# A change to a kernel

A Trainium2 kernel in raw Bass. Each change is traced through the code before it is run; then its result is given, and at the end why.

## The inputs

The reference program's inputs, by name, type and shape:

~~~text
x: float32 [8, 100, 256]
ctx_1024: float32 [8, 361, 256]
mask_Bx1x1xS2_bk0: bool [8, 1, 1, 361]
L0_xattn_Wq: float32 [256, 256]
L0_xattn_Wk: float32 [256, 256]
L0_xattn_Wv: float32 [256, 256]
L0_xattn_Wo: float32 [256, 256]
L0_xattn_rel_bias: float32 [16, 32]
L0_ffn_w_gate: float32 [768, 256]
L0_ffn_w_up: float32 [768, 256]
L0_ffn_w_down: float32 [256, 768]
~~~

## The kernel

This version passes the check below. Parts that the changes do not touch are left out, as marked.

~~~python
from contextlib import ExitStack
import numpy as np
import concourse.bass as bass
from concourse import mybir
ALU = mybir.AluOpType
ACT = mybir.ActivationFunctionType
AX = mybir.AxisListType
F32 = mybir.dt.float32
F32R = mybir.dt.float32r
BF16 = mybir.dt.bfloat16
I16 = mybir.dt.int16
U16 = mybir.dt.uint16
U8 = mybir.dt.uint8
RMAX = bass.bass_isa.ReduceOp.max
P = 128
B, TQ, TK, DM = 8, 100, 361, 256
H, DK = 16, 16
GH = 4
NG = H // GH
NI = B * NG
NH = NI * GH
KC = DM // P
NT = 3
KT = (TK + NT - 1) // NT
TKE = TK + TK % 2
TKP = NT * KT
HW = 4 * DK
PW = 2 * (HW + DK)
NTOK = B * TQ
HALF = NTOK // 2
FF = 768
FC = FF // P
WBLK = 32
NBLK = FC * DM // WBLK
NREL = TQ + TK - 1
NBUCKET = 32
MASKED = float(2.0 ** 100)
LN_EPS = 1e-5
PRODUCTS = [(0, 0), (0, 1), (1, 0)]
ACT_QMAX = 32767.0
W_QMAX = 7.0
MIN_SCALE = 1e-12
UBITS = 65536.0
ROUND = 1.5 * 2.0 ** 23
FAR_FROM = [8, 12, 16, 23, 32, 46, 64, 91]
def bucket_of(rel):
    dist = abs(rel)
    bucket = dist if dist < 8 else 7 + sum(dist >= d for d in FAR_FROM)
    return bucket + (NBUCKET // 2 if rel > 0 else 0)
def build(nc, x, ctxT, mask, wqT, wkT, wvT, woT, relT, w_gate, w_up, w_down, onehot, hmask, ident, out):
    rel_row = nc.dram_tensor("rel_row", [H, NREL], F32, kind="Internal")
    with ExitStack() as ctx:
        def sb(name, shape, dt=F32):
            return ctx.enter_context(nc.sbuf_tensor(name, shape, dt))
        def sem(name):
            return ctx.enter_context(nc.semaphore(name))
        bank = [ctx.enter_context(nc.psum_tensor(f"bank{n}", [P, 512], F32)) for n in range(8)]
# ... lines 58 to 60 left out
        region_ffw = sb("region_ffw", [P, 3 * FC * DM])
        region_w = sb("region_w", [P, 3 * KC * DM])
# ... lines 63 to 66 left out
        x_sb = sb("x_sb", [TQ, B, DM])
# ... lines 68 to 70 left out
        ident_sb = sb("ident_sb", [P, P])
# ... lines 72 to 77 left out
        ffw = region_ffw[:].rearrange("p (m n) -> p m n", m=3)
# ... lines 79 to 81 left out
        xn = region_x[0:TQ, :].rearrange("p (b d) -> p b d", b=B)
# ... lines 83 to 93 left out
        attnT = region_xT[:].rearrange("p (s n) -> p s n", s=NI // 2)
        stats = sb("stats", [TQ, B, 6])
        mv = sb("mv", [TQ, B, 2])
        veps = sb("veps", [TQ, B])
        rstd = sb("rstd", [TQ, B])
# ... lines 99 to 102 left out
        part = sb("part", [P, 5, 2 * FC])
        amax = sb("amax", [P, 5])
        gmax = sb("gmax", [P, 5])
        scl = sb("scl", [P, 5, 4])
        unit = sb("unit", [P, 2])
        wT = region_k[:, 0:6 * FC * DM].rearrange("p (m s n) -> p m s n", m=3, s=2)
        xq = region_q[:, 0:2 * KC * NTOK].rearrange("p (s k n) -> p s k n", s=2, k=KC)
        oq = [t[:, 0:FC * NTOK].rearrange("p (k n) -> p k n", k=FC) for t in (region_q, region_k)]
        gate, up = (t[:, 0:FC * NTOK].rearrange("p (c n) -> p c n", c=FC) for t in (region_ctx, region_bias))
        g_int, u_int = (region_v[:, m * FC * NTOK // 2:(m + 1) * FC * NTOK // 2].bitcast(I16).rearrange("p (c n) -> p c n", c=FC)
                        for m in range(2))
        s_int = region_ffw[:, 0:FC * NTOK // 2].bitcast(U16).rearrange("p (c n) -> p c n", c=FC)
        x_int = region_ffw[:, FC * NTOK // 2:(FC + KC) * NTOK // 2].bitcast(I16).rearrange("p (c n) -> p c n", c=KC)
# ... lines 116 to 118 left out
        dve_step, pool_step = sem("dve_step"), sem("pool_step")
        ln_var, ln_rstd, xn_done = sem("ln_var"), sem("ln_rstd"), sem("xn_done")
# ... lines 121 to 126 left out
        pt_ready = sem("pt_ready")
        o_ready, rsum_done, attn_done = sem("o_ready"), sem("rsum_done"), sem("attn_done")
        tail_pe, tail_act, tail_dve = sem("tail_pe"), sem("tail_act"), sem("tail_dve")
        amax_ready, gmax_ready, scale_ready = sem("amax_ready"), sem("gmax_ready"), sem("scale_ready")
        sig_ready, sint_ready = sem("sig_ready"), sem("sint_ready")
        XT_BEFORE, Q_BEFORE = 3, 4
        def of_batch(b):
            return [("k", b, m) for m in range(KC)] + [("v", b, t) for t in range(NT)]
# ... lines 135 to 141 left out
        def on_dve(n):
            return jobs[n][0] in ("q", "k")
        def dve_after(n):
            return sum(on_dve(m) for m in range(n + 1))
# ... lines 146 to 155 left out
        P_WO, P_XT, P_GU = 9 + B // 2, 9 + B, 9 + B + 4 * FC
        A_GU = 9 + B // 2
        T_RES = 9 + B // 2
        T_XT = T_RES + 1
        T_O = T_XT + 1
        T_OUT = T_O
        FILLS = 7
        SCALES_AFTER, ROUND_AFTER = (2, 3, 4), (4, 5, 6)
        block = ctx.enter_context(nc.Block())
        @block.sync
        def _(sp):
            sp.dma_start(onehot_sb[:], onehot).then_inc(loaded["const"], 16)
            sp.dma_start(rel_sb[:], relT).then_inc(loaded["const"], 16)
            sp.dma_start(wk_sb, wkT.rearrange("(c p) m -> p c m", p=P)).then_inc(loaded["wk"], 16)
            for b in range(B):
                sp.dma_start(ctxT_sb[:, b], ctxT[:, b]).then_inc(ctx_loaded[b], 16)
            sp.wait_ge(act_evac, first_job["rel"] + 1)
            sp.dma_start(rel_row.ap(), relrow_sb[:]).then_inc(relrow_stored, 16)
            sp.wait_ge(relrow_stored, 16)
            window = bass.AP(rel_row, 0, [[1, TQ], [NREL, H], [1, TK]])
            sp.dma_start(bias_sb[:], window).then_inc(bias_loaded, 16)
            for c in range(B // 2):
                sp.wait_ge(tail_dve, T_OUT + c + 1)
                sp.dma_start(out[:, 2 * c:2 * c + 2, :], x_sb[:, 2 * c:2 * c + 2, :]).then_inc(out_stored, 16)
            sp.wait_ge(out_stored, 16 * (B // 2))
        @block.gpsimd
        def _(pool):
            steps = [0]
            def link(ins):
                steps[0] += 1
                ins.then_inc(pool_step, 1)
                pool.wait_ge(pool_step, steps[0])
            pool.dma_start(mask_u8, mask.rearrange("b n -> (b n)").partition_broadcast(TQ)).then_inc(loaded["mask"], 16)
            nc.gpsimd.memset(mhalf[:], -0.5).then_inc(fill_done, 1)
            nc.gpsimd.memset(kst[:, :, TK:].bitcast(F32), 0.0).then_inc(fill_done, 1)
            nc.gpsimd.memset(amax[:], 0.0).then_inc(fill_done, 1)
            def rsqrt_of_var(n):
                pool.wait_ge(ln_var, n)
                link(nc.gpsimd.tensor_scalar(veps[:], mv[:, :, 1], LN_EPS, None, ALU.add))
                nc.gpsimd.tensor_tensor(rstd[:], veps[:], mhalf[:], ALU.pow).then_inc(ln_rstd, 1)
            rsqrt_of_var(1)
            pool.wait_ge(loaded["mask"], 16)
            nc.gpsimd.tensor_scalar(mask_add[:].rearrange("p b n -> p (b n)"), mask_u8, -1.0, MASKED,
                                    ALU.add, ALU.mult).then_inc(mask_done, 1)
            def prepare(b, g, i):
                u = g % 2
                pool.wait_ge(loaded["const"], 64)
                if not (isinstance(i, int) and i < 2):
                    pool.wait_ge(scores_ready, i * GH - GH)
                nc.gpsimd.tensor_tensor(
                    qm[:, u, 0], qh[:, bass.ds(i, 1), :].bitcast(F32).to_broadcast([P, GH, TQ]),
                    hmask_sb[:].unsqueeze(2).to_broadcast([P, GH, TQ]), ALU.mult).then_inc(qm_high, 1)
                pool.wait_ge(mask_done, 1)
                if not (isinstance(i, int) and i < 2):
                    pool.wait_ge(z_done, i * GH - GH)
                nc.gpsimd.tensor_tensor(
                    mbias[:, u], bias_sb[:, g * GH:(g + 1) * GH, :],
                    mask_add[:, bass.ds(b, 1), :].to_broadcast([TQ, GH, TK]), ALU.add).then_inc(bias_ready, 1)
            def blocks(m):
                return ffw[:, m, :].rearrange("p (n k) -> p n k", k=WBLK)
            for m in range(3):
                pool.wait_ge(winv_done, m + 1)
                nc.gpsimd.tensor_tensor(blocks(m), blocks(m), winv[:, m, :].unsqueeze(2).to_broadcast([P, NBLK, WBLK]),
                                        ALU.mult).then_inc(wdiv_done, 1)
            for m in range(3):
                pool.wait_ge(wround_done, m + 1)
                nc.gpsimd.tensor_tensor(blocks(m), blocks(m), wscale[:, m, :].unsqueeze(2).to_broadcast([P, NBLK, WBLK]),
                                        ALU.mult).then_inc(ffw_done, 1)
            pool.wait_ge(job_done, last_job["xT"] + 1)
            pairs = v_st[:].rearrange("p u t a w -> p (u t a) w")
            for at, n, value in ((0, 2 * DK, 0.0), (2 * DK, DK, 1.0), (3 * DK, HW, 0.0), (HW + 3 * DK, DK, 1.0)):
                nc.gpsimd.memset(pairs[:, :, at:at + n], value).then_inc(fill_done, 1)
            pool.wait_ge(act_evac, last_job["q"] + 1)
            pool.wait_ge(dve_evac, dve_after(last_job["q"]))
            pool.wait_ge(bias_loaded, 16)
            pool.wait_ge(job_done, half_used)
            for g in range(NG):
                prepare(0, g, g)
            with nc.gpsimd.Fori(1, B) as b:
                for g in range(NG):
                    prepare(b, g, b * NG + g)
            rsqrt_of_var(2)
            for n in range(5):
                pool.wait_ge(amax_ready, n + 1)
                nc.gpsimd.partition_all_reduce(gmax[:, n:n + 1], amax[:, n:n + 1], P, RMAX).then_inc(gmax_ready, 1)
        @block.tensor
        def _(pe):
# ... lines 243 to 291 left out
            def weigh(p, j):
                i = p * 2 + j // GH
                u, pair, second = j // GH, j % GH // 2, j % 2
                o = bank[6 + u][pair * HW:(pair + 1) * HW, 0:TQ]
                pe.wait_ge(pt_ready, p * 8 + j + 1)
                if j % GH == 0:
                    pe.wait_ge(v_ready, i + 1)
                    if not (isinstance(i, int) and i < 2):
                        pe.wait_ge(attn_done, i - 1)
                for t in range(NT):
                    mm = nc.tensor.matmul(o, v_st[:, u, t, pair, second * HW:(second + 1) * HW],
                                          pT[:, j % 4, t * TQ:(t + 1) * TQ],
                                          start=(not second and t == 0), stop=(bool(second) and t == NT - 1))
                mm.then_inc(o_ready, 1)
            def two_steps(p, last):
                static = isinstance(p, int)
                for j in range(8):
                    if not (last and j + 3 >= 8):
                        m = p * 8 + (j + 3)
                        jj = (j + 3) % 8
                        scores(None, jj, m, p * 2 + (j + 3) // GH, static and m < 4)
                    n = p * 8 + j
                    bk = bank[4 + j % 2]
                    pe.wait_ge(prob_ready, n + 1)
                    if not (static and n < 2):
                        pe.wait_ge(pt_ready, n - 1)
                    for t in range(NT):
                        mm = nc.tensor.transpose(bk[0:KT, t * TQ:(t + 1) * TQ], prob[:, j % 4, t * KT:(t + 1) * KT],
                                                 ident_sb[0:TQ, 0:TQ])
                    mm.then_inc(t_ready, 1)
                    if j > 0:
                        weigh(p, j - 1)
                    elif not (static and p == 0):
                        weigh(p - 1, 7)
# ... lines 326 to 334 left out
            pe.wait_ge(ffw_done, 3)
            pe.wait_ge(z_done, NH)
            pe.wait_ge(pt_ready, NH)
            pe.wait_ge(attn_done, NI)
            for r in range(9):
                m, c = r // 3, r % 3
                if r >= 8:
                    pe.wait_ge(tail_dve, r - 7)
                for j in range(4):
                    t = 4 * c + j
                    at = (t % FC) * DM + (t // FC) * P if m < 2 else (t % KC) * FF + (t // KC) * P
                    mm = nc.tensor.transpose(bank[r % 8][:, j * P:(j + 1) * P], ffw[:, m, at:at + P], ident_sb[:])
                mm.then_inc(tail_pe, 1)
            pe.wait_ge(loaded["wo"], 16)
            pe.wait_ge(tail_dve, 9)
            for c in range(B // 2):
                for j in range(2):
                    for k in range(KC):
                        mm = nc.tensor.matmul(bank[4 + c][0:TQ, j * DM:(j + 1) * DM], attnT[:, (2 * c + j) * KC + k, :],
                                              wo_sb[:, k, :], start=(k == 0), stop=(k == KC - 1))
                mm.then_inc(tail_pe, 1)
            for c in range(B // 2):
                pe.wait_ge(xn_done, B // 2 + c + 1)
# ... lines 358 to 361 left out
                mm.then_inc(tail_pe, 1)
            pe.wait_ge(tail_dve, T_XT)
            for r in range(4 * FC):
                m, fc, hf = r // (2 * FC), r // 2 % FC, r % 2
                pe.wait_ge(tail_act, A_GU + max(r - 7, 0))
# ... lines 367 to 371 left out
                mm.then_inc(tail_pe, 1)
            pe.wait_ge(tail_act, A_GU + 4 * FC)
            for c in range(B // 2):
                pe.wait_ge(tail_dve, T_O)
                for j in range(2):
                    for k in range(FC):
                        for ws, xs in PRODUCTS:
                            mm = nc.tensor.matmul(bank[c][0:TQ, j * DM:(j + 1) * DM], oq[xs][:, k, (2 * c + j) * TQ:(2 * c + j + 1) * TQ],
                                                  wT[:, 2, ws, k * DM:(k + 1) * DM], start=(k == 0 and (ws, xs) == PRODUCTS[0]),
                                                  stop=(k == FC - 1 and (ws, xs) == PRODUCTS[-1]))
                mm.then_inc(tail_pe, 1)
        @block.scalar
        def _(act):
            act.dma_start(x_sb[:], x).then_inc(loaded["x"], 16)
            act.dma_start(ident_sb[:], ident).then_inc(loaded["const"], 16)
            act.dma_start(hmask_sb[:], hmask).then_inc(loaded["const"], 16)
            act.dma_start(wv_sb[:], wvT.rearrange("(c p) m -> p c m", p=P)).then_inc(loaded["wv"], 16)
            act.dma_start(wq_sb, wqT.rearrange("(c p) g m -> p c g m", p=P)).then_inc(loaded["wq"], 16)
            act.dma_start(ffw[:, 0, :].rearrange("p (c i) -> p c i", c=FC),
                          w_gate.rearrange("(c p) i -> p c i", p=P)).then_inc(loaded["ffw"], 16)
# ... lines 392 to 426 left out
            def two_steps(p, last):
                for j in range(8):
                    n = p * 8 + j
                    if not (last and j == 7):
                        exponent(p, (j + 1) % 8, n + 1)
                    act.wait_ge(t_ready, n + 1)
                    if not (isinstance(n, int) and n < 4):
                        act.wait_ge(o_ready, n - 3)
                    nc.scalar.copy(pT[:, j % 4, :], bank[4 + j % 2][0:KT, 0:NT * TQ]).then_inc(pt_ready, 1)
                    if j == 1:
                        stage_values(p * 2 + 1, 1)
                    if j == 5 and not last:
                        stage_values(p * 2 + 2, 0)
            act.wait_ge(fill_done, FILLS)
            act.wait_ge(act_evac, len(jobs))
            stage_values(0, 0)
            exponent(0, 0, 0)
# ... lines 444 to 447 left out
            for r in range(9):
                act.wait_ge(tail_pe, r + 1)
                nc.scalar.copy(wT[:, r // 3, 0, r % 3 * 512:(r % 3 + 1) * 512], bank[r % 8][:]).then_inc(tail_act, 1)
            act.wait_ge(tail_pe, P_XT)
            act.wait_ge(scale_ready, 1)
            for c in range(B // 2):
                nc.scalar.activation(x_int[:, :, 2 * c * TQ:2 * (c + 1) * TQ],
                                     bank[c][:, 0:4 * TQ].rearrange("p (k n) -> p k n", k=KC),
                                     ACT.Copy, scale=scl[:, 0, 2:3]).then_inc(tail_act, 1)
            def gate_up(r):
                m, fc, hf = r // (2 * FC), r // 2 % FC, r % 2
                act.wait_ge(tail_pe, P_XT + r + 1)
                nc.scalar.copy((gate, up)[m][:, fc, hf * HALF:(hf + 1) * HALF], bank[r % 8][:, 0:HALF]).then_inc(tail_act, 1)
            for r in range(4 * FC):
                gate_up(r)
            act.wait_ge(scale_ready, 2)
            for fc in range(FC):
                act.wait_ge(sint_ready, fc + 1)
                nc.scalar.activation(gate[:, fc, :], g_int[:, fc, :], ACT.Sigmoid,
                                     scale=scl[:, 1, 1:2]).then_inc(sig_ready, 1)
        @block.vector
        def _(dve):
            steps = [0]
            def link(ins):
                steps[0] += 1
                ins.then_inc(dve_step, 1)
                dve.wait_ge(dve_step, steps[0])
            def variance(rep):
                for b in range(B):
                    if rep:
                        if b % 2 == 0:
                            dve.wait_ge(tail_pe, 9 + b // 2 + 1)
                            link(nc.vector.tensor_tensor(x_sb[:, b:b + 2, :], bank[4 + b // 2][0:TQ, :].rearrange("p (j d) -> p j d", j=2),
                                                         x_sb[:, b:b + 2, :], ALU.add))
                            dve.sem_inc(tail_dve, 1)
                    ins = nc.vector.bn_stats(stats[:, b, :], x_sb[:, b, :])
                link(ins)
                for b in range(B):
                    ins = nc.vector.bn_aggr(mv[:, b, :], stats[:, b, :])
                ins.then_inc(ln_var, 1)
            def normalize_tokens(rep):
                dve.wait_ge(ln_rstd, rep + 1)
                for b in range(B):
                    ins = nc.vector.tensor_scalar(xn[:, b, :], x_sb[:, b, :], mv[:, b, 0:1], rstd[:, b:b + 1],
                                                  ALU.subtract, ALU.mult)
                    if b % 2 == 1:
                        ins.then_inc(xn_done, 1)
            def weight_scales(m):
                link(nc.vector.tensor_reduce(wmax[:, m, :], ffw[:, m, :].rearrange("p (n k) -> p n k", k=WBLK), AX.X, ALU.max,
                                             apply_absolute_value=True))
                link(nc.vector.tensor_scalar(wscale[:, m, :], wmax[:, m, :], 1.0 / W_QMAX, MIN_SCALE, ALU.mult, ALU.max))
                nc.vector.reciprocal(winv[:, m, :], wscale[:, m, :]).then_inc(winv_done, 1)
            def round_weights(m):
                dve.wait_ge(wdiv_done, m + 1)
                link(nc.vector.tensor_scalar(ffw[:, m, :], ffw[:, m, :], ROUND, -ROUND, ALU.add, ALU.add))
                nc.vector.tensor_scalar(ffw[:, m, :], ffw[:, m, :], W_QMAX, -W_QMAX - 1.0, ALU.min, ALU.max).then_inc(wround_done, 1)
            dve.wait_ge(loaded["x"], 16)
            variance(0)
            for n, (kind, a, c) in enumerate(jobs):
                if not on_dve(n):
                    continue
                bk = bank[n % 8]
                dve.wait_ge(act_evac, n + 1)
                if kind == "q":
                    part_of = [t[:].rearrange("p (b g) q -> p b g q", g=NG)[:, c * B // 2:(c + 1) * B // 2, a, :] for t in (qh, ql)]
# ... lines 513 to 520 left out
                if (kind, c) == ("k", KC - 1):
                    if a == 0:
                        normalize_tokens(0)
                    if a in SCALES_AFTER:
                        dve.wait_ge(loaded["ffw"], 48)
                        weight_scales(SCALES_AFTER.index(a))
                    if a in ROUND_AFTER:
# ... lines 528 to 547 left out
            def normalize(i, u, s):
                dve.wait_ge(o_ready, i * GH + GH)
                o = bank[6 + u]
                nc.vector.reciprocal(rsum[:, u, :], o[:, 0:TQ]).then_inc(rsum_done, 1)
                dve.wait_ge(rsum_done, i + 1)
                for pair in range(2):
                    values, sums = pair * HW, pair * HW + 2 * DK
                    rows = (2 * u + pair) * 2 * DK
                    ins = nc.vector.tensor_tensor(
                        attnT[rows:rows + 2 * DK, bass.ds(s, 1), :].rearrange("p a n -> p (a n)"), o[values:values + 2 * DK, 0:TQ],
                        rsum[sums:sums + 2 * DK, u, :], ALU.mult)
                ins.then_inc(attn_done, 1)
            def two_steps(p, last):
                for j in range(8):
                    if not (last and j + 2 >= 8):
                        biased((j + 2) % 8, p * 8 + j + 2, p * 2 + (j + 2) // GH)
                    if j == 1 and not (isinstance(p, int) and p == 0):
                        normalize(p * 2 - 1, 1, p - 1)
                    if j == 5:
                        normalize(p * 2, 0, p)
                    if j % GH == 2 and not last:
                        mask_low(p * 2 + 2 + j // GH, j // GH)
# ... lines 570 to 581 left out
            for r in range(9):
                dve.wait_ge(tail_act, r + 1)
                wcols = slice(r % 3 * 512, (r % 3 + 1) * 512)
                nc.vector.tensor_tensor(wT[:, r // 3, 1, wcols], bank[r % 8][:], wT[:, r // 3, 0, wcols].bitcast(F32),
                                        ALU.subtract).then_inc(tail_dve, 1)
            variance(1)
            normalize_tokens(1)
            def scale_of(n, s_in):
                t, s, inv, f = (scl[:, n, c:c + 1] for c in range(4))
                dve.wait_ge(gmax_ready, n + 1)
                if s_in is None:
                    link(nc.vector.tensor_scalar(s, gmax[:, n:n + 1], 1.0 / ACT_QMAX, MIN_SCALE, ALU.mult, ALU.max))
                    nc.vector.reciprocal(inv, s).then_inc(scale_ready, 1)
                    return
                link(nc.vector.tensor_scalar(t, gmax[:, n:n + 1], s_in, 1.0 / ACT_QMAX, ALU.mult, ALU.mult))
                link(nc.vector.tensor_scalar(s, t, MIN_SCALE, None, ALU.max))
                link(nc.vector.reciprocal(inv, s))
                link(nc.vector.tensor_tensor(f, inv, s_in, ALU.mult))
                dve.sem_inc(scale_ready, 1)
            dve.wait_ge(xn_done, B)
            nc.vector.tensor_reduce(amax[0:TQ, 0:1], xn[:], AX.XY, ALU.max, apply_absolute_value=True).then_inc(amax_ready, 1)
            scale_of(0, None)
            dve.wait_ge(tail_act, A_GU)
            link(nc.vector.tensor_copy(xq[:, 0], x_int[:]))
            nc.vector.tensor_tensor(xq[:, 1], x_int[:], xq[:, 0].bitcast(F32), ALU.subtract).then_inc(tail_dve, 1)
            def maxima(n, m):
                for r in range(2 * FC):
                    dve.wait_ge(tail_act, A_GU + m * 2 * FC + r + 1)
                    ins = nc.vector.tensor_reduce(part[:, n, r:r + 1], (gate, up)[m][:, r // 2, r % 2 * HALF:(r % 2 + 1) * HALF],
                                                  AX.X, ALU.max, apply_absolute_value=True)
                link(ins)
                nc.vector.tensor_reduce(amax[:, n:n + 1], part[:, n, 0:2 * FC], AX.X, ALU.max).then_inc(amax_ready, 1)
            maxima(1, 0)
            scale_of(1, scl[:, 0, 1:2])
            for fc in range(FC):
                nc.vector.tensor_scalar(g_int[:, fc, :], gate[:, fc, :], scl[:, 1, 3:4], None, ALU.mult).then_inc(sint_ready, 1)
            maxima(2, 1)
            scale_of(2, scl[:, 0, 1:2])
            for fc in range(FC):
                nc.vector.tensor_scalar(u_int[:, fc, :], up[:, fc, :], scl[:, 2, 3:4], None, ALU.mult)
            for fc in range(FC):
                dve.wait_ge(sig_ready, fc + 1)
                link(nc.vector.tensor_scalar(s_int[:, fc, :], gate[:, fc, :], UBITS, None, ALU.mult))
                link(nc.vector.tensor_tensor(gate[:, fc, :], g_int[:, fc, :], s_int[:, fc, :], ALU.mult))
                ins = nc.vector.tensor_reduce(part[:, 3, fc:fc + 1], gate[:, fc, :], AX.X, ALU.max, apply_absolute_value=True)
            link(ins)
            nc.vector.tensor_reduce(amax[:, 3:4], part[:, 3, 0:FC], AX.X, ALU.max).then_inc(amax_ready, 1)
            unit = scl[:, 0, 3:4]
            link(nc.vector.tensor_scalar(unit, scl[:, 1, 1:2], 1.0 / UBITS, None, ALU.mult))
            scale_of(3, unit)
            for fc in range(FC):
                link(nc.vector.tensor_scalar(g_int[:, fc, :], gate[:, fc, :], scl[:, 3, 3:4], None, ALU.mult))
                link(nc.vector.tensor_tensor(up[:, fc, :], g_int[:, fc, :], u_int[:, fc, :], ALU.mult))
                ins = nc.vector.tensor_reduce(part[:, 4, fc:fc + 1], up[:, fc, :], AX.X, ALU.max, apply_absolute_value=True)
            link(ins)
            nc.vector.tensor_reduce(amax[:, 4:5], part[:, 4, 0:FC], AX.X, ALU.max).then_inc(amax_ready, 1)
            unit = scl[:, 0, 0:1]
            link(nc.vector.tensor_tensor(unit, scl[:, 3, 1:2], scl[:, 2, 1:2], ALU.mult))
            scale_of(4, unit)
            for fc in range(FC):
                link(nc.vector.tensor_scalar(g_int[:, fc, :], up[:, fc, :], scl[:, 4, 3:4], None, ALU.mult))
                link(nc.vector.tensor_copy(oq[0][:, fc, :], g_int[:, fc, :]))
                ins = nc.vector.tensor_tensor(oq[1][:, fc, :], g_int[:, fc, :], oq[0][:, fc, :].bitcast(F32), ALU.subtract)
            ins.then_inc(tail_dve, 1)
            for c in range(B // 2):
                dve.wait_ge(tail_pe, P_GU + c + 1)
                nc.vector.scalar_tensor_tensor(
                    out=x_sb[:, 2 * c:2 * c + 2, :].rearrange("p j d -> p (j d)"), in0=bank[c][0:TQ, :],
                    scalar=scl[0:TQ, 4, 1:2], in1=x_sb[:, 2 * c:2 * c + 2, :].rearrange("p j d -> p (j d)"),
                    op0=ALU.mult, op1=ALU.add).then_inc(tail_dve, 1)
def kernel(x, ctx_1024, mask_Bx1x1xS2_bk0, L0_xattn_Wq, L0_xattn_Wk, L0_xattn_Wv, L0_xattn_Wo, L0_xattn_rel_bias,
# ... lines 653 to 680 left out
    for name, a in layout.items():
        a = np.ascontiguousarray(a)
        arrays[f"in_{name}"] = a
        args.append(nc.dram_tensor(f"in_{name}", a.shape, mybir.dt.from_np(a.dtype), kind="ExternalInput").ap())
    out = nc.dram_tensor("out_y", (TQ, B, DM), F32, kind="ExternalOutput").ap()
# ... lines 686 to 689 left out
~~~

## The check

Each version is built for the chip and then run in the instruction-level simulator with its race detector on. The run must end, and the outputs must be finite and agree with the reference within bounds. A version can fail by a data race, a semaphore race, a deadlock, NaN or inf, wrong values, a read of memory that it has not written, or a refusal by the build. The simulator fills memory that was never written with NaN and refuses most reads of bytes that still belong to an earlier tile.

## Change 1, to the kernel above

~~~diff
--- before.py
+++ after.py
@@ -112,7 +112,7 @@
         g_int, u_int = (region_v[:, m * FC * NTOK // 2:(m + 1) * FC * NTOK // 2].bitcast(I16).rearrange("p (c n) -> p c n", c=FC)
                         for m in range(2))
         s_int = region_ffw[:, 0:FC * NTOK // 2].bitcast(U16).rearrange("p (c n) -> p c n", c=FC)
-        x_int = region_ffw[:, FC * NTOK // 2:(FC + KC) * NTOK // 2].bitcast(I16).rearrange("p (c n) -> p c n", c=KC)
+        x_int = region_w[:, 0:KC * NTOK // 2].bitcast(I16).rearrange("p (c n) -> p c n", c=KC)
         loaded = {n: sem(f"loaded_{n}") for n in ("x", "wq", "wk", "wv", "wo", "const", "mask", "ffw")}
         ctx_loaded = [sem(f"ctx_loaded{b}") for b in range(B)]
         relrow_stored, bias_loaded, out_stored = sem("relrow_stored"), sem("bias_loaded"), sem("out_stored")
@@ -126,9 +126,16 @@
         scores_ready, z_done, prob_ready, t_ready = sem("scores_ready"), sem("z_done"), sem("prob_ready"), sem("t_ready")
         pt_ready = sem("pt_ready")
         o_ready, rsum_done, attn_done = sem("o_ready"), sem("rsum_done"), sem("attn_done")
-        tail_pe, tail_act, tail_dve = sem("tail_pe"), sem("tail_act"), sem("tail_dve")
+        wo_made, res_done = sem("wo_made"), sem("res_done")
+        w_turned, w_high, w_low = sem("w_turned"), sem("w_high"), sem("w_low")
+        x_turned, xint_act, xint_dve = sem("x_turned"), sem("xint_act"), sem("xint_dve")
+        x_high, x_low = sem("x_high"), sem("x_low")
         amax_ready, gmax_ready, scale_ready = sem("amax_ready"), sem("gmax_ready"), sem("scale_ready")
-        sig_ready, sint_ready = sem("sig_ready"), sem("sint_ready")
+        gu_made, gu_copied, gint_done = sem("gu_made"), sem("gu_copied"), sem("gint_done")
+        sig_done, sint_done, h_done = sem("sig_done"), sem("sint_done"), sem("h_done")
+        uint_done, hint_done, o_done = sem("uint_done"), sem("hint_done"), sem("o_done")
+        oint_done, o_high, o_low = sem("oint_done"), sem("o_high"), sem("o_low")
+        down_made, y_done = sem("down_made"), sem("y_done")
         XT_BEFORE, Q_BEFORE = 3, 4
         def of_batch(b):
             return [("k", b, m) for m in range(KC)] + [("v", b, t) for t in range(NT)]
@@ -153,12 +160,11 @@
             first_job.setdefault(kind, n)
             last_job[kind] = n
         half_used = jobs.index(("v", 3, NT - 1)) + 1
-        P_WO, P_XT, P_GU = 9 + B // 2, 9 + B, 9 + B + 4 * FC
-        A_GU = 9 + B // 2
-        T_RES = 9 + B // 2
-        T_XT = T_RES + 1
-        T_O = T_XT + 1
-        T_OUT = T_O
+        WGROUPS = 9
+        W_GATE, W_UP = 3, 6
+        GROUPS = 4 * FC
+        def group(r):
+            return r // (2 * FC), r // FC % 2, r % FC
         FILLS = 7
         SCALES_AFTER, ROUND_AFTER = (2, 3, 4), (4, 5, 6)
         block = ctx.enter_context(nc.Block())
@@ -175,9 +181,13 @@
             window = bass.AP(rel_row, 0, [[1, TQ], [NREL, H], [1, TK]])
             sp.dma_start(bias_sb[:], window).then_inc(bias_loaded, 16)
             for c in range(B // 2):
-                sp.wait_ge(tail_dve, T_OUT + c + 1)
+                sp.wait_ge(y_done, 2 * c + 2)
                 sp.dma_start(out[:, 2 * c:2 * c + 2, :], x_sb[:, 2 * c:2 * c + 2, :]).then_inc(out_stored, 16)
             sp.wait_ge(out_stored, 16 * (B // 2))
+        def turned(c):
+            return bank[c][:, 0:4 * TQ].rearrange("p (k n) -> p k n", k=KC)
+        def of_tokens(t, c):
+            return t[:, :, 2 * c * TQ:2 * (c + 1) * TQ]
         @block.gpsimd
         def _(pool):
             steps = [0]
@@ -235,9 +245,11 @@
                 for g in range(NG):
                     prepare(b, g, b * NG + g)
             rsqrt_of_var(2)
-            for n in range(5):
+            def over_partitions(n):
                 pool.wait_ge(amax_ready, n + 1)
                 nc.gpsimd.partition_all_reduce(gmax[:, n:n + 1], amax[:, n:n + 1], P, RMAX).then_inc(gmax_ready, 1)
+            for n in range(5):
+                over_partitions(n)
         @block.tensor
         def _(pe):
             pe.wait_ge(loaded["const"], 64)
@@ -332,54 +344,74 @@
                 two_steps(p, False)
             two_steps(NI // 2 - 1, True)
             weigh(NI // 2 - 1, 7)
+            def turn_weights(r):
+                m, c = r // 3, r % 3
+                bk = bank[4 + r % 4]
+                if r >= 4:
+                    pe.wait_ge(w_low, r - 3)
+                for j in range(4):
+                    n = 4 * c + j
+                    at = (n % FC) * DM + (n // FC) * P if m < 2 else (n % KC) * FF + (n // KC) * P
+                    mm = nc.tensor.transpose(bk[:, j * P:(j + 1) * P], ffw[:, m, at:at + P], ident_sb[:])
+                mm.then_inc(w_turned, 1)
             pe.wait_ge(ffw_done, 3)
+            pe.wait_ge(pt_ready, NH)
             pe.wait_ge(z_done, NH)
-            pe.wait_ge(pt_ready, NH)
-            pe.wait_ge(attn_done, NI)
-            for r in range(9):
-                m, c = r // 3, r % 3
-                if r >= 8:
-                    pe.wait_ge(tail_dve, r - 7)
-                for j in range(4):
-                    t = 4 * c + j
-                    at = (t % FC) * DM + (t // FC) * P if m < 2 else (t % KC) * FF + (t // KC) * P
-                    mm = nc.tensor.transpose(bank[r % 8][:, j * P:(j + 1) * P], ffw[:, m, at:at + P], ident_sb[:])
-                mm.then_inc(tail_pe, 1)
+            turn_weights(0)
+            turn_weights(1)
             pe.wait_ge(loaded["wo"], 16)
-            pe.wait_ge(tail_dve, 9)
             for c in range(B // 2):
+                pe.wait_ge(attn_done, 2 * NG * (c + 1))
                 for j in range(2):
                     for k in range(KC):
-                        mm = nc.tensor.matmul(bank[4 + c][0:TQ, j * DM:(j + 1) * DM], attnT[:, (2 * c + j) * KC + k, :],
+                        mm = nc.tensor.matmul(bank[c][0:TQ, j * DM:(j + 1) * DM], attnT[:, (2 * c + j) * KC + k, :],
                                               wo_sb[:, k, :], start=(k == 0), stop=(k == KC - 1))
-                mm.then_inc(tail_pe, 1)
+                mm.then_inc(wo_made, 1)
+            for r in range(2, 6):
+                turn_weights(r)
             for c in range(B // 2):
+                pe.wait_ge(res_done, c + 1)
                 pe.wait_ge(xn_done, B // 2 + c + 1)
                 for j in range(2):
                     for k in range(KC):
                         mm = nc.tensor.transpose(bank[c][:, (2 * k + j) * TQ:(2 * k + j + 1) * TQ],
                                                  xn[:, 2 * c + j, k * P:(k + 1) * P], ident_sb[0:TQ, 0:TQ])
-                mm.then_inc(tail_pe, 1)
-            pe.wait_ge(tail_dve, T_XT)
-            for r in range(4 * FC):
-                m, fc, hf = r // (2 * FC), r // 2 % FC, r % 2
-                pe.wait_ge(tail_act, A_GU + max(r - 7, 0))
+                mm.then_inc(x_turned, 1)
+            for r in range(6, WGROUPS):
+                turn_weights(r)
+            pe.wait_ge(w_low, W_GATE)
+            for r in range(GROUPS):
+                m, hf, fc = group(r)
+                if fc == 0 and m == 0:
+                    pe.wait_ge(x_low, B // 4 * (hf + 1))
+                if r == 4:
+                    pe.wait_ge(w_low, WGROUPS)
+                if r >= 8:
+                    pe.wait_ge(gu_copied, r - 7)
                 for k in range(KC):
                     for ws, xs in PRODUCTS:
                         mm = nc.tensor.matmul(bank[r % 8][:, 0:HALF], wT[:, m, ws, k * FF + fc * P:k * FF + (fc + 1) * P],
                                               xq[:, xs, k, hf * HALF:(hf + 1) * HALF], start=(k == 0 and (ws, xs) == PRODUCTS[0]),
                                               stop=(k == KC - 1 and (ws, xs) == PRODUCTS[-1]))
-                mm.then_inc(tail_pe, 1)
-            pe.wait_ge(tail_act, A_GU + 4 * FC)
-            for c in range(B // 2):
-                pe.wait_ge(tail_dve, T_O)
-                for j in range(2):
-                    for k in range(FC):
-                        for ws, xs in PRODUCTS:
-                            mm = nc.tensor.matmul(bank[c][0:TQ, j * DM:(j + 1) * DM], oq[xs][:, k, (2 * c + j) * TQ:(2 * c + j + 1) * TQ],
-                                                  wT[:, 2, ws, k * DM:(k + 1) * DM], start=(k == 0 and (ws, xs) == PRODUCTS[0]),
-                                                  stop=(k == FC - 1 and (ws, xs) == PRODUCTS[-1]))
-                mm.then_inc(tail_pe, 1)
+                mm.then_inc(gu_made, 1)
+            def down(b, k, ws, xs):
+                first, final = (k == 0 and (ws, xs) == PRODUCTS[0]), (k == FC - 1 and (ws, xs) == (0, 1))
+                return nc.tensor.matmul(bank[b][0:TQ, 0:DM], oq[xs][:, k, b * TQ:(b + 1) * TQ],
+                                        wT[:, 2, ws, k * DM:(k + 1) * DM], start=first, stop=final)
+            pe.wait_ge(gu_copied, GROUPS)
+            for k in range(FC - 1):
+                pe.wait_ge(o_high, k + 1)
+                for b in range(B):
+                    down(b, k, 0, 0)
+                    down(b, k, 1, 0)
+                pe.wait_ge(o_low, k + 1)
+                for b in range(B):
+                    down(b, k, 0, 1)
+            pe.wait_ge(o_low, FC)
+            for b in range(B):
+                down(b, FC - 1, 0, 0)
+                down(b, FC - 1, 1, 0)
+                down(b, FC - 1, 0, 1).then_inc(down_made, 1)
         @block.scalar
         def _(act):
             act.dma_start(x_sb[:], x).then_inc(loaded["x"], 16)
@@ -445,26 +477,45 @@
             with nc.scalar.Fori(1, NI // 2 - 1) as p:
                 two_steps(p, False)
             two_steps(NI // 2 - 1, True)
-            for r in range(9):
-                act.wait_ge(tail_pe, r + 1)
-                nc.scalar.copy(wT[:, r // 3, 0, r % 3 * 512:(r % 3 + 1) * 512], bank[r % 8][:]).then_inc(tail_act, 1)
-            act.wait_ge(tail_pe, P_XT)
+            def weights_high(r):
+                act.wait_ge(w_turned, r + 1)
+                nc.scalar.copy(wT[:, r // 3, 0, r % 3 * 512:(r % 3 + 1) * 512], bank[4 + r % 4][:]).then_inc(w_high, 1)
+            for r in range(6):
+                weights_high(r)
             act.wait_ge(scale_ready, 1)
+            for c in range(B // 4):
+                act.wait_ge(x_turned, c + 1)
+                nc.scalar.activation(of_tokens(x_int, c), turned(c), ACT.Copy, scale=scl[:, 0, 2:3]).then_inc(xint_act, 1)
             for c in range(B // 2):
-                nc.scalar.activation(x_int[:, :, 2 * c * TQ:2 * (c + 1) * TQ],
-                                     bank[c][:, 0:4 * TQ].rearrange("p (k n) -> p k n", k=KC),
-                                     ACT.Copy, scale=scl[:, 0, 2:3]).then_inc(tail_act, 1)
-            def gate_up(r):
-                m, fc, hf = r // (2 * FC), r // 2 % FC, r % 2
-                act.wait_ge(tail_pe, P_XT + r + 1)
-                nc.scalar.copy((gate, up)[m][:, fc, hf * HALF:(hf + 1) * HALF], bank[r % 8][:, 0:HALF]).then_inc(tail_act, 1)
-            for r in range(4 * FC):
-                gate_up(r)
+                if c < B // 4:
+                    act.wait_ge(xint_act, c + 1)
+                else:
+                    act.wait_ge(xint_dve, c - B // 4 + 1)
+                nc.scalar.copy(of_tokens(xq[:, 0], c), of_tokens(x_int, c)).then_inc(x_high, 1)
+            for r in range(6, WGROUPS):
+                weights_high(r)
+            def copy_group(r):
+                m, hf, fc = group(r)
+                act.wait_ge(gu_made, r + 1)
+                nc.scalar.copy((gate, up)[m][:, fc, hf * HALF:(hf + 1) * HALF], bank[r % 8][:, 0:HALF]).then_inc(gu_copied, 1)
+            for r in range(2 * FC + 2):
+                copy_group(r)
             act.wait_ge(scale_ready, 2)
             for fc in range(FC):
-                act.wait_ge(sint_ready, fc + 1)
-                nc.scalar.activation(gate[:, fc, :], g_int[:, fc, :], ACT.Sigmoid,
-                                     scale=scl[:, 1, 1:2]).then_inc(sig_ready, 1)
+                act.wait_ge(gint_done, fc + 1)
+                nc.scalar.activation(gate[:, fc, :], g_int[:, fc, :], ACT.Sigmoid, scale=scl[:, 1, 1:2]).then_inc(sig_done, 1)
+                if fc < FC - 1:
+                    copy_group(2 * FC + 2 + 2 * fc)
+                act.wait_ge(sig_done, fc + 1)
+                nc.scalar.activation(s_int[:, fc, :], gate[:, fc, :], ACT.Copy, scale=UBITS).then_inc(sint_done, 1)
+                if fc < FC - 1:
+                    copy_group(2 * FC + 3 + 2 * fc)
+            act.wait_ge(scale_ready, 3)
+            for fc in range(FC):
+                nc.scalar.activation(u_int[:, fc, :], up[:, fc, :], ACT.Copy, scale=scl[:, 2, 3:4]).then_inc(uint_done, 1)
+                if fc > 0:
+                    act.wait_ge(scale_ready, 4)
+                    nc.scalar.activation(g_int[:, fc, :], gate[:, fc, :], ACT.Copy, scale=scl[:, 3, 3:4]).then_inc(hint_done, 1)
         @block.vector
         def _(dve):
             steps = [0]
@@ -472,26 +523,15 @@
                 steps[0] += 1
                 ins.then_inc(dve_step, 1)
                 dve.wait_ge(dve_step, steps[0])
-            def variance(rep):
-                for b in range(B):
-                    if rep:
-                        if b % 2 == 0:
-                            dve.wait_ge(tail_pe, 9 + b // 2 + 1)
-                            link(nc.vector.tensor_tensor(x_sb[:, b:b + 2, :], bank[4 + b // 2][0:TQ, :].rearrange("p (j d) -> p j d", j=2),
-                                                         x_sb[:, b:b + 2, :], ALU.add))
-                            dve.sem_inc(tail_dve, 1)
-                    ins = nc.vector.bn_stats(stats[:, b, :], x_sb[:, b, :])
-                link(ins)
+            def variance():
                 for b in range(B):
                     ins = nc.vector.bn_aggr(mv[:, b, :], stats[:, b, :])
                 ins.then_inc(ln_var, 1)
-            def normalize_tokens(rep):
-                dve.wait_ge(ln_rstd, rep + 1)
-                for b in range(B):
-                    ins = nc.vector.tensor_scalar(xn[:, b, :], x_sb[:, b, :], mv[:, b, 0:1], rstd[:, b:b + 1],
-                                                  ALU.subtract, ALU.mult)
-                    if b % 2 == 1:
-                        ins.then_inc(xn_done, 1)
+            def normalize_tokens(b):
+                ins = nc.vector.tensor_scalar(xn[:, b, :], x_sb[:, b, :], mv[:, b, 0:1], rstd[:, b:b + 1],
+                                              ALU.subtract, ALU.mult)
+                if b % 2 == 1:
+                    ins.then_inc(xn_done, 1)
             def weight_scales(m):
                 link(nc.vector.tensor_reduce(wmax[:, m, :], ffw[:, m, :].rearrange("p (n k) -> p n k", k=WBLK), AX.X, ALU.max,
                                              apply_absolute_value=True))
@@ -502,7 +542,10 @@
                 link(nc.vector.tensor_scalar(ffw[:, m, :], ffw[:, m, :], ROUND, -ROUND, ALU.add, ALU.add))
                 nc.vector.tensor_scalar(ffw[:, m, :], ffw[:, m, :], W_QMAX, -W_QMAX - 1.0, ALU.min, ALU.max).then_inc(wround_done, 1)
             dve.wait_ge(loaded["x"], 16)
-            variance(0)
+            for b in range(B):
+                ins = nc.vector.bn_stats(stats[:, b, :], x_sb[:, b, :])
+            link(ins)
+            variance()
             for n, (kind, a, c) in enumerate(jobs):
                 if not on_dve(n):
                     continue
@@ -520,7 +563,9 @@
                 ins.then_inc(dve_evac, 1)
                 if (kind, c) == ("k", KC - 1):
                     if a == 0:
-                        normalize_tokens(0)
+                        dve.wait_ge(ln_rstd, 1)
+                        for b in range(B):
+                            normalize_tokens(b)
                     if a in SCALES_AFTER:
                         dve.wait_ge(loaded["ffw"], 48)
                         weight_scales(SCALES_AFTER.index(a))
@@ -579,13 +624,37 @@
                 two_steps(p, False)
             two_steps(NI // 2 - 1, True)
             normalize(NI - 1, 1, NI // 2 - 1)
-            for r in range(9):
-                dve.wait_ge(tail_act, r + 1)
+            def weights_low(r):
+                dve.wait_ge(w_high, r + 1)
                 wcols = slice(r % 3 * 512, (r % 3 + 1) * 512)
-                nc.vector.tensor_tensor(wT[:, r // 3, 1, wcols], bank[r % 8][:], wT[:, r // 3, 0, wcols].bitcast(F32),
-                                        ALU.subtract).then_inc(tail_dve, 1)
-            variance(1)
-            normalize_tokens(1)
+                nc.vector.tensor_tensor(wT[:, r // 3, 1, wcols], bank[4 + r % 4][:], wT[:, r // 3, 0, wcols].bitcast(F32),
+                                        ALU.subtract).then_inc(w_low, 1)
+            weights_low(0)
+            weights_low(1)
+            for c in range(B // 2):
+                dve.wait_ge(wo_made, c + 1)
+                pair = x_sb[:, 2 * c:2 * c + 2, :]
+                nc.vector.tensor_tensor(pair, bank[c][0:TQ, :].rearrange("p (j d) -> p j d", j=2), pair,
+                                        ALU.add).then_inc(res_done, 1)
+                dve.wait_ge(res_done, c + 1)
+                for b in (2 * c, 2 * c + 1):
+                    ins = nc.vector.bn_stats(stats[:, b, :], x_sb[:, b, :])
+            link(ins)
+            variance()
+            weights_low(2)
+            weights_low(3)
+            dve.wait_ge(ln_rstd, 2)
+            for c in range(B // 2 + 1):
+                if c < B // 2:
+                    normalize_tokens(2 * c)
+                    normalize_tokens(2 * c + 1)
+                if c > 0:
+                    dve.wait_ge(xn_done, B // 2 + c)
+                    ins = nc.vector.tensor_reduce(part[0:TQ, 0, c - 1:c], xn[:, 2 * c - 2:2 * c, :], AX.XY, ALU.max,
+                                                  apply_absolute_value=True)
+            link(ins)
+            nc.vector.tensor_reduce(amax[0:TQ, 0:1], part[0:TQ, 0, 0:B // 2], AX.X, ALU.max).then_inc(amax_ready, 1)
+            weights_low(4)
             def scale_of(n, s_in):
                 t, s, inv, f = (scl[:, n, c:c + 1] for c in range(4))
                 dve.wait_ge(gmax_ready, n + 1)
@@ -598,57 +667,75 @@
                 link(nc.vector.reciprocal(inv, s))
                 link(nc.vector.tensor_tensor(f, inv, s_in, ALU.mult))
                 dve.sem_inc(scale_ready, 1)
-            dve.wait_ge(xn_done, B)
-            nc.vector.tensor_reduce(amax[0:TQ, 0:1], xn[:], AX.XY, ALU.max, apply_absolute_value=True).then_inc(amax_ready, 1)
             scale_of(0, None)
-            dve.wait_ge(tail_act, A_GU)
-            link(nc.vector.tensor_copy(xq[:, 0], x_int[:]))
-            nc.vector.tensor_tensor(xq[:, 1], x_int[:], xq[:, 0].bitcast(F32), ALU.subtract).then_inc(tail_dve, 1)
-            def maxima(n, m):
-                for r in range(2 * FC):
-                    dve.wait_ge(tail_act, A_GU + m * 2 * FC + r + 1)
-                    ins = nc.vector.tensor_reduce(part[:, n, r:r + 1], (gate, up)[m][:, r // 2, r % 2 * HALF:(r % 2 + 1) * HALF],
-                                                  AX.X, ALU.max, apply_absolute_value=True)
+            dve.wait_ge(scale_ready, 1)
+            for c in range(B // 4, B // 2):
+                dve.wait_ge(x_turned, c + 1)
+                nc.vector.tensor_scalar(of_tokens(x_int, c), turned(c), scl[:, 0, 2:3], None, ALU.mult).then_inc(xint_dve, 1)
+            for c in range(B // 2):
+                dve.wait_ge(x_high, c + 1)
+                nc.vector.tensor_tensor(of_tokens(xq[:, 1], c), of_tokens(x_int, c), of_tokens(xq[:, 0], c).bitcast(F32),
+                                        ALU.subtract).then_inc(x_low, 1)
+            for r in range(5, WGROUPS):
+                weights_low(r)
+            def largest_of_group(r):
+                m, hf, fc = group(r)
+                dve.wait_ge(gu_copied, r + 1)
+                return nc.vector.tensor_reduce(part[:, 1 + m, hf * FC + fc:hf * FC + fc + 1],
+                                               (gate, up)[m][:, fc, hf * HALF:(hf + 1) * HALF],
+                                               AX.X, ALU.max, apply_absolute_value=True)
+            def largest(n, pieces, ins):
                 link(ins)
-                nc.vector.tensor_reduce(amax[:, n:n + 1], part[:, n, 0:2 * FC], AX.X, ALU.max).then_inc(amax_ready, 1)
-            maxima(1, 0)
+                nc.vector.tensor_reduce(amax[:, n:n + 1], part[:, n, 0:pieces], AX.X, ALU.max).then_inc(amax_ready, 1)
+            for r in range(2 * FC):
+                ins = largest_of_group(r)
+            largest(1, 2 * FC, ins)
             scale_of(1, scl[:, 0, 1:2])
             for fc in range(FC):
-                nc.vector.tensor_scalar(g_int[:, fc, :], gate[:, fc, :], scl[:, 1, 3:4], None, ALU.mult).then_inc(sint_ready, 1)
-            maxima(2, 1)
+                nc.vector.tensor_scalar(g_int[:, fc, :], gate[:, fc, :], scl[:, 1, 3:4], None, ALU.mult).then_inc(gint_done, 1)
+            link(nc.vector.tensor_scalar(unit[:, 0:1], scl[:, 1, 1:2], 1.0 / UBITS, None, ALU.mult))
+            largest_of_group(2 * FC)
+            ins = largest_of_group(2 * FC + 1)
+            for fc in range(FC + 1):
+                if fc < FC:
+                    dve.wait_ge(sint_done, fc + 1)
+                    nc.vector.tensor_tensor(gate[:, fc, :], g_int[:, fc, :], s_int[:, fc, :], ALU.mult).then_inc(h_done, 1)
+                if fc < FC - 1:
+                    largest_of_group(2 * FC + 2 + 2 * fc)
+                    ins = largest_of_group(2 * FC + 3 + 2 * fc)
+                elif fc == FC - 1:
+                    largest(2, 2 * FC, ins)
+                if fc > 0:
+                    dve.wait_ge(h_done, fc)
+                    gated_max = nc.vector.tensor_reduce(part[:, 3, fc - 1:fc], gate[:, fc - 1, :], AX.X, ALU.max,
+                                                        apply_absolute_value=True)
+            largest(3, FC, gated_max)
             scale_of(2, scl[:, 0, 1:2])
+            scale_of(3, unit[:, 0:1])
+            link(nc.vector.tensor_scalar(g_int[:, 0, :], gate[:, 0, :], scl[:, 3, 3:4], None, ALU.mult))
+            for fc in range(FC + 1):
+                if fc < FC:
+                    dve.wait_ge(uint_done, fc + 1)
+                    if fc > 0:
+                        dve.wait_ge(hint_done, fc)
+                    nc.vector.tensor_tensor(up[:, fc, :], g_int[:, fc, :], u_int[:, fc, :], ALU.mult).then_inc(o_done, 1)
+                if fc > 0:
+                    dve.wait_ge(o_done, fc)
+                    ins = nc.vector.tensor_reduce(part[:, 4, fc - 1:fc], up[:, fc - 1, :], AX.X, ALU.max,
+                                                  apply_absolute_value=True)
+            link(nc.vector.tensor_tensor(unit[:, 1:2], scl[:, 3, 1:2], scl[:, 2, 1:2], ALU.mult))
+            largest(4, FC, ins)
+            scale_of(4, unit[:, 1:2])
             for fc in range(FC):
-                nc.vector.tensor_scalar(u_int[:, fc, :], up[:, fc, :], scl[:, 2, 3:4], None, ALU.mult)
-            for fc in range(FC):
-                dve.wait_ge(sig_ready, fc + 1)
-                link(nc.vector.tensor_scalar(s_int[:, fc, :], gate[:, fc, :], UBITS, None, ALU.mult))
-                link(nc.vector.tensor_tensor(gate[:, fc, :], g_int[:, fc, :], s_int[:, fc, :], ALU.mult))
-                ins = nc.vector.tensor_reduce(part[:, 3, fc:fc + 1], gate[:, fc, :], AX.X, ALU.max, apply_absolute_value=True)
-            link(ins)
-            nc.vector.tensor_reduce(amax[:, 3:4], part[:, 3, 0:FC], AX.X, ALU.max).then_inc(amax_ready, 1)
-            unit = scl[:, 0, 3:4]
-            link(nc.vector.tensor_scalar(unit, scl[:, 1, 1:2], 1.0 / UBITS, None, ALU.mult))
-            scale_of(3, unit)
-            for fc in range(FC):
-                link(nc.vector.tensor_scalar(g_int[:, fc, :], gate[:, fc, :], scl[:, 3, 3:4], None, ALU.mult))
-                link(nc.vector.tensor_tensor(up[:, fc, :], g_int[:, fc, :], u_int[:, fc, :], ALU.mult))
-                ins = nc.vector.tensor_reduce(part[:, 4, fc:fc + 1], up[:, fc, :], AX.X, ALU.max, apply_absolute_value=True)
-            link(ins)
-            nc.vector.tensor_reduce(amax[:, 4:5], part[:, 4, 0:FC], AX.X, ALU.max).then_inc(amax_ready, 1)
-            unit = scl[:, 0, 0:1]
-            link(nc.vector.tensor_tensor(unit, scl[:, 3, 1:2], scl[:, 2, 1:2], ALU.mult))
-            scale_of(4, unit)
-            for fc in range(FC):
-                link(nc.vector.tensor_scalar(g_int[:, fc, :], up[:, fc, :], scl[:, 4, 3:4], None, ALU.mult))
-                link(nc.vector.tensor_copy(oq[0][:, fc, :], g_int[:, fc, :]))
-                ins = nc.vector.tensor_tensor(oq[1][:, fc, :], g_int[:, fc, :], oq[0][:, fc, :].bitcast(F32), ALU.subtract)
-            ins.then_inc(tail_dve, 1)
-            for c in range(B // 2):
-                dve.wait_ge(tail_pe, P_GU + c + 1)
-                nc.vector.scalar_tensor_tensor(
-                    out=x_sb[:, 2 * c:2 * c + 2, :].rearrange("p j d -> p (j d)"), in0=bank[c][0:TQ, :],
-                    scalar=scl[0:TQ, 4, 1:2], in1=x_sb[:, 2 * c:2 * c + 2, :].rearrange("p j d -> p (j d)"),
-                    op0=ALU.mult, op1=ALU.add).then_inc(tail_dve, 1)
+                nc.vector.tensor_scalar(g_int[:, fc, :], up[:, fc, :], scl[:, 4, 3:4], None, ALU.mult).then_inc(oint_done, 1)
+                dve.wait_ge(oint_done, fc + 1)
+                nc.vector.tensor_copy(oq[0][:, fc, :], g_int[:, fc, :]).then_inc(o_high, 1)
+                dve.wait_ge(o_high, fc + 1)
+                nc.vector.tensor_tensor(oq[1][:, fc, :], g_int[:, fc, :], oq[0][:, fc, :].bitcast(F32), ALU.subtract).then_inc(o_low, 1)
+            for b in range(B):
+                dve.wait_ge(down_made, b + 1)
+                nc.vector.scalar_tensor_tensor(out=x_sb[:, b, :], in0=bank[b][0:TQ, 0:DM], scalar=scl[0:TQ, 4, 1:2],
+                                               in1=x_sb[:, b, :], op0=ALU.mult, op1=ALU.add).then_inc(y_done, 1)
 def kernel(x, ctx_1024, mask_Bx1x1xS2_bk0, L0_xattn_Wq, L0_xattn_Wk, L0_xattn_Wv, L0_xattn_Wo, L0_xattn_rel_bias,
            L0_ffn_w_gate, L0_ffn_w_up, L0_ffn_w_down):
     import concourse.bacc as bacc
~~~

### Trace

1. The diff in order.
 - `x_int` moves from `region_ffw` to `region_w[:, 0:800]`.
 - `tail_pe/act/dve`, `sig_ready` and `sint_ready` give way to per-purpose semaphores. The P_, A_ and T_ constants become `WGROUPS`, `W_GATE`, `GROUPS` and `group(r)`.
 - SP waits on `y_done`. `turned` and `of_tokens` are new, and the Pool reduction becomes a function.
 - PE: weight transposes use banks 4..7, wo and x transposes use banks 0..3, gate/up takes a half-major order, and down uses one bank per batch.
 - ACT: copies of `xq` high, and `s_int`, `u_int` and rows 1..5 of the second `g_int` move to it; half of `x_int` stays on it.
 - DVE: the tail is interleaved differently, `unit` is now the SBUF tensor, and `link` is called late on saved instructions.

2. Does `x_int` in `region_w` overwrite live weights? It takes 2*800/2 = 800 of 1536 fp32 columns. The aliases of `region_w` are partly left out, and `wo_sb` is the latest candidate. ACT writes after `scale_ready` 1, which DVE gives after `wait_ge(wo_made, c + 1)` up to 4, so all wo matmuls are complete. DVE's own writes follow the same waits. Closed. The move also frees `region_ffw` while `turn_weights(6..8)` still reads it.

3. First tail transposes. `turn_weights(0)` and `(1)` write banks 4 and 5. The `attn_done` wait no longer precedes them, but `pt_ready` NH covers ACT's reads of 4 and 5. Banks 6 and 7 are still read by `normalize`; they are first rewritten at r=2 and 3, after wo's c=3 wait `attn_done >= 2*4*4 = 32 = NI`. Banks 0..3 are guarded by `z_done` NH, although `scores` and `biased` are not printed.

4. Does wo at c read finished `attnT`? Columns go up to (2c+1)*2+1 = 4c+3, which are heads groups i up to 8c+7. The wait is 8(c+1). For c=0 it is 8 and for c=3 it is 32. Exact.

5. Weight bank reuse: r=4 (bank 4) waits `w_low` 1, r=5 waits 2, r=8 waits 5. `weights_low(r)` follows `w_high` r+1, so both readers are done. The last trip, r=8 on bank 4, needs `weights_low(4)`, which DVE issues before `scale_of(0)`. It does not depend on r=8.

6. Could the interleaving deadlock? PE runs 0, 1, wo, 2..5, x turns, 6..8, gate/up. DVE runs low 0, 1, residuals, low 2, 3, normalize, maximum, low 4, scale 0, x_int, x_low, low 5..8. ACT runs high 0..5, x_int, x high, high 6..8.
 - DVE's low 2 needs turn 2, which needs wo only. PE's x turn needs `res_done` and `xn_done` 5..8, all available after low 3, which needs turn 3.
 - ACT's `scale_ready` 1 needs low 4, which needs high 4 and so turn 4, guarded by `w_low` 1.
 - x high c=2,3 needs `xint_dve`, which needs `scale_ready` 1 and `x_turned`. Nothing points back. Closed.

7. Residual and norm. x transposes reuse bank c after `res_done` c+1, whose instruction read that bank. `bn_stats` waits on `res_done` for the new `x_sb`. `xn_done` stands at 4 after pass 0; DVE waits 4+c for the pair c-1, and PE waits 4+c+1. `part[0:TQ, 0, 0:4]` is full before the final reduce, and the linked last reduce completes after the earlier ones. Partitions 100..127 of `amax` hold the memset zero.

8. `x_int` and `xq`. Chunks 0,1 are ACT's from banks 0,1; chunks 2,3 are DVE's from banks 2,3; no bank is shared. ACT's high copy waits `xint_act` or `xint_dve`; DVE's low waits `x_high`. SBUF int16 reads and PSUM fp32 reads are legal on both. The bank layout (2k+j)*TQ matches `turned` with k outer and 200 columns.

9. Gate/up banks. r=0 waits `x_low` 2, which follows both DVE reads of banks 2,3 in DVE's strict FIFO, and `x_high` 1,2 behind ACT's reads of 0,1. r=6 (hf=1) waits 4. r=4 (bank 4) waits `w_low` 9, which frees 4..7. r=0..3 use only m=0 weights, covered by `W_GATE` 3. r=8 waits `gu_copied` 1 and r=23 waits 16 (bank 7, r=15). Closed.

10. ACT copies 0..13, then 14+2fc and 15+2fc for fc 0..4, ending at 23. Their number is 24. DVE needs 12 for scale 1, then 13 and 14, then 15 after `sint_done` 1. ACT issues copy 14 before `s_int` 0 and copy 15 after it, so both arrive. PE's r=22 waits 15, and ACT copy 14 needs `gu_made` 15 only.

11. Gate row hazards. Sigmoid overwrites `gate[fc]` after `gint_done`; `s_int` reads it after `sig_done`; the product overwrites it after `sint_done`; its maximum waits `h_done`. `s_int` lies in `region_ffw[0:2400]`, whose last PE readers, the turns, precede gate/up. A sigmoid of exactly 1.0 would give 65536 in U16; the Trainium skill does not say how ACT converts it. That needs a very large gate value, and nothing printed shows one.

12. Late `link(ins)`. At fc=5, `ins` is group 23's reduce and no other `link` was issued since, so the count is exact. At the end, `link(unit[:, 1:2])` comes before `largest(4, FC, ins)`, while `ins` is the earlier instruction. With s previous steps, `ins` brings s+1 and the unit product s+2. The wait for s+1 can pass on `ins` alone: is something read too early? Only the wait for s+2 follows, with no instruction between, and then both are complete. Both increments come from DVE in a fixed order. Closed.

13. `scale_of(2)` waits `gmax_ready` 3; `amax_ready` 3 and 4 are both already issued. `scale_of(3)` reads `unit[:, 0:1]`, linked earlier. ACT's `u_int` waits `scale_ready` 3, behind DVE's view of `gu_copied` 24. `g_int[0]` is DVE's; rows 1..5 are ACT's with `hint_done` fc matching row fc. `up[fc]` is overwritten after `uint_done` fc+1, so ACT has read it. Rows 0, 1 and 5 check.

14. Down. `oq[1]` covers `region_k` columns 0..4799; `wT` m=2 begins at 6144, and m=0,1 are read out by then. `oq[0]` replaces `xq` after all gate/up copies. All eight banks wait `gu_copied` 24. Each bank has one group: start at k=0 (0,0), flags off until k=5 (0,1). k=0..4 wait `o_high` and `o_low` k+1; k=5 waits `o_low` 6. DVE reads bank b after `down_made` b+1, when PE writes only later banks. SP stores pairs at `y_done` 2, 4, 6, 8.

15. The riskiest accesses are the PE writes into banks 2 and 3 at gate/up r=2,3, closed by `pe.wait_ge(x_low, B // 4 * (hf + 1))`, and the reversed late `link`, closed by the second wait. What remains open is unseen aliasing and ACT's integer conversion. The forecast is that the version passes.

Verdict before the run: it passes the check (chance of passing: 82 in 100).

### Result

The version passed the check.

## Why change 1 passed

A near version failed with a data race:

~~~text
RaceCondition: Single-core race (core 0)
READ(scl) without proper synchronization with prior op WRITE(scl) which is DVE instruction #600, but this READ is only synchronized with DVE instructions through #599.
Prior Instruction I-2091 : DVE Reciprocal wait:S[dve_step]>=13 out=[dt.float32@scl_set+2:[[20, 128], [1, 1]]] in=[dt.float32@scl_set+1:[[20, 128], [1, 1]]]  update:S[scale_ready]++1
[cut]
~~~

From that version to this one:

~~~diff
--- before.py
+++ after.py
@@ -669,4 +669,5 @@
                 dve.sem_inc(scale_ready, 1)
             scale_of(0, None)
+            dve.wait_ge(scale_ready, 1)
             for c in range(B // 4, B // 2):
                 dve.wait_ge(x_turned, c + 1)
~~~

The easiest place to break is a new same-engine read. Inside `scale_of(0, None)`, DVE's `nc.vector.reciprocal(inv, s).then_inc(scale_ready, 1)` writes `scl[:, 0, 2:3]` and returns without `link`. Before the change, the printed readers of that column were ACT's activations, behind `act.wait_ge(scale_ready, 1)`. The change gives chunks 2 and 3 to DVE, whose `nc.vector.tensor_scalar(of_tokens(x_int, c), turned(c), scl[:, 0, 2:3], None, ALU.mult)` follows at once.

`dve.wait_ge(scale_ready, 1)` keeps it right: the first increment is that reciprocal's, and DVE is the only engine that raises the semaphore. The near version differs only by this line. Its message names a DVE Reciprocal writing `scl_set+2` with `update:S[scale_ready]++1` as DVE #600, while the read is ordered only through #599. The message does not name the reader; it is likely the `tensor_scalar` above. `x_turned` counts PE transposes and says nothing about the reciprocal.

The rule comes from the message and the Trainium skill's VectorE page: on trn2 the DRAIN does not make a same-engine read-after-write safe. The page measured a stale per-partition scalar after `tensor_reduce`. This reciprocal pair on a chip: not run.

The trace in hindsight. The forecast rests on the bank, order and count traces of steps 3 to 10 and 12 to 14, whose recounted numbers hold. The deciding wait was missed, though: step 8 closed DVE's `x_int` write on banks, dtypes and `xint_dve` and never asked who orders its scalar operand, and step 15 ranked banks 2 and 3 and the late `link` as riskiest. So the reasons for the pass are incomplete. Step 3 left the `z_done` guard of banks 0 to 3 partly on unprinted `scores` and `biased`, and step 2 left the aliases of `region_w` open; the result settles both for the checker. Step 11's doubt about 65536 in U16 is settled only for the test's inputs.

To carry over. When work moves onto the engine that also computes its `[P, 1]` scale, check that a wait or an explicit drain orders the engine behind the instruction that writes that scale; here the wait on the other engine's data, `x_turned`, does not cover it.
